# A change to a kernel

A Trainium2 kernel in raw Bass. Each change is traced through the code before it is run; then its result is given, and at the end why.

## The inputs

From the reference program:

~~~python
kernel_name = 'mk_conv_preact_d4_conv_nchw64_r2_b1ac08'
~~~

The reference program's inputs, by name, type and shape:

~~~text
x: float32 [32, 32, 56, 56]
L0_conv_W: float32 [56, 56]
L1_conv_spatial_weight: float32 [25]
L2_conv_w: float32 [1, 1, 3]
L3_conv_temperature: float32 [4, 1, 1]
L3_conv_w_qkv: float32 [160, 32]
L3_conv_w_dw3: float32 [160, 1, 3, 3]
L3_conv_w_dw5: float32 [160, 1, 5, 5]
L3_conv_w_dw7: float32 [160, 1, 7, 7]
L3_conv_w_fuse: float32 [160, 480]
L3_conv_b_fuse: float32 [160]
L3_conv_w_proj: float32 [32, 32]
~~~

## The kernel

This version passes the check below. Parts that the changes do not touch are left out, as marked.

~~~python
from contextlib import ExitStack
from itertools import chain
import numpy as np
import concourse.bass as bass
from concourse import mybir
B, C, H, W = 32, 32, 56, 56
N = H * W
P = 128
TB = P // C
T = B // TB
CS = C // 2
UB = P // CS
# ... lines 13 to 20 left out
NF = 4
SEG = N // NF
TC = 112
NM = SEG // TC
EPS_GN = 1e-5
NWD = 5
NP = 4
ARENA = 48400
def network(n):
    stages, p = [], 1
    while p < n:
        k = p
        while k >= 1:
            pieces, full = [], n // (2 * p)
            rem, base = n - full * 2 * p, full * 2 * p
# ... lines 36 to 56 left out
def pair_views(buf, piece, unit):
    base, nb, sb, j0, ng, sg, w, d = piece
# ... lines 59 to 72 left out
def packed_view(buf, at, piece, unit):
    _, nb, sb, _, ng, sg, w, _ = piece
    r = buf[:, at * unit:(at + size(piece)) * unit]
    if sg == 0:
        return r if sb == 0 else r.rearrange("p (b k) -> p b k", b=nb)
    if sb == 0:
        return r.rearrange("p (g k) -> p g k", g=ng)
    return r.rearrange("p (b g k) -> p b g k", b=nb, g=ng)
def placed(stages):
    out, at = [], 0
    for pieces in stages:
        rows, here = [], 0
        for piece in pieces:
# ... lines 86 to 90 left out
def in_lots(stages):
    out = []
    for rows in stages:
        first, second = [], []
        for piece, at in rows:
            base, nb, sb, j0, ng, sg, w, d = piece
# ... lines 97 to 100 left out
            elif sb == 0 and base == 0:
                if sg == 0:
                    second.append((piece, at))
                else:
                    most = 512 // w
                    first.append(((base, nb, sb, j0, most, sg, w, d), at))
                    if ng > most:
                        second.append(((base, nb, sb, j0 + most * sg, ng - most, sg, w, d), at + most * w))
            elif base >= BIG:
                second.append((piece, at))
            else:
                most = BIG // sb
                first.append(((base, min(nb, most), sb, j0, ng, sg, w, d), at))
                if nb > most:
                    second.append(((base + most * sb, nb - most, sb, j0, ng, sg, w, d), at + most * ng * w))
        out.append((first, second))
    return out
def touched(lot):
    base = set()
    for (at, nb, sb, j0, ng, sg, w, d), _ in lot:
        for b in range(nb):
            for g in range(ng):
                for i in range(w):
                    low = at + b * sb + j0 + g * sg + i
                    base |= {low, low + d}
    return base
BIG = 2048
ROW_NET, ROW_PAIRS = placed(network(N))
ROW_LOTS = in_lots([rows for _, rows, _ in ROW_NET])
LAST_LEVEL = next(q for q, (_, rows, _) in enumerate(ROW_NET) if rows[0][0][7] == BIG)
# ... lines 131 to 134 left out
for q, (first, second) in enumerate(ROW_LOTS):
    assert sum(size(x) for x, _ in first + second) == ROW_NET[q][2]
# ... lines 137 to 139 left out
IMG_NET, IMG_PAIRS = placed(network(H))
TMP = max(max(n for _, _, n in ROW_NET), W * max(n for _, _, n in IMG_NET))
# ... lines 142 to 144 left out
def program(nc, x, wdct_t, keep, ident_in, same_batch, same_head, shifts, sw, gate_w, temp,
            wqkv, dw3, dw5, dw7, fuse_t, bias_in, proj_t, out):
    f32, u8 = mybir.dt.float32, mybir.dt.uint8
    ALU, ACT, AX = mybir.AluOpType, mybir.ActivationFunctionType, mybir.AxisListType
    ctx = ExitStack()
    with ctx:
# ... lines 151 to 161 left out
        row_masks = nc.dram_tensor("row_masks", (T, P, ROW_PAIRS), u8).ap()
        img_masks = nc.dram_tensor("img_masks", (U * 2, P, IMG_PAIRS * W), u8).ap()
# ... lines 164 to 168 left out
        xpad_u = xpad.rearrange("(u b c) n -> u b c n", b=UB, c=C)
        def sb(name, shape, dt=f32):
            return ctx.enter_context(nc.sbuf_tensor(name, shape, dt))
        arena = sb("arena", [P, ARENA])
        masks = sb("masks", [P, 4, TMP], u8)
        ident = sb("ident", [P, P])
        head1 = sb("head1", [P, P])
# ... lines 176 to 181 stand in the diff
        stats = sb("stats", [P, 7, 6])
        psum = ctx.enter_context(nc.psum_tensor("psum", [P, 8, 512], f32))
        def take(state, cols):
            at = state[0]
            state[0] += cols
            assert state[0] <= ARENA, state
            return arena[:, at:at + cols]
        sems = {}
        early = ctx.enter_context(ExitStack())
        def sem(name, scope=ctx):
            if name not in sems:
                sems[name] = scope.enter_context(nc.semaphore(name))
            return sems[name]
        round_done = sem("round_done")
        go = {n: sem("go_" + n) for n in ("pe", "act", "dve", "pool")}
        def end_round(eng, name):
            eng.drain().then_inc(round_done, 1)
            eng.wait_ge(go[name], 1)
            eng.sem_clear(go[name])
        def close_round(sp, used, names=("pe", "act", "dve", "pool")):
# ... lines 202 to 213 left out
        s_const, s_rows, s_imgw, s_img, s_ydct = (sem(n, early) for n in (
            "s_const", "s_rows", "s_imgw", "s_img", "s_ydct"))
        s_chain, s_sq_in, s_sq_out = sem("s_chain", early), sem("s_sq_in", early), sem("s_sq_out", early)
        s_dct1, s_dct1c, s_dct2, s_dct2c = (sem(n, early) for n in ("s_dct1", "s_dct1c", "s_dct2", "s_dct2c"))
        s_taps, s_wmm, s_wcp = sem("s_taps", early), sem("s_wmm", early), sem("s_wcp", early)
        s_zero, s_norm = sem("s_zero", early), sem("s_norm", early)
        setup_sems = [s_const, s_rows, s_imgw, s_img, s_ydct, s_chain, s_sq_in, s_sq_out,
                      s_dct1, s_dct1c, s_dct2, s_dct2c, s_taps, s_wmm, s_wcp, s_zero, s_norm]
        st = [0]
# ... lines 223 to 235 left out
        keep_sb = masks[:, 0, 0:2 * 8 * W].rearrange("p (c i j) -> p c i j", c=2, i=8)
# ... lines 237 to 243 left out
        def setup_sync(sp):
            for dst, src in ((ident[:, :], ident_in), (ones4, same_batch), (head1[:, :], same_head), (wdct[0:H, :], wdct_t),
# ... lines 246 to 248 left out
            for g, (c0, cn) in enumerate(parts):
# ... lines 250 to 254 left out
            for g, (c0, cn) in enumerate(parts):
# ... lines 256 to 273 left out
        def setup_vector(dve):
# ... lines 275 to 285 left out
            link(last)
            link(nc.vector.bn_aggr(small[0:NI, 0:2], stats[0:NI].rearrange("p a b -> p (a b)")))
            nc.vector.tensor_scalar_add(small[0:NI, 2:3], small[0:NI, 1:2], EPS_GN).then_inc(s_sq_in, 1)
            dve.wait_ge(s_sq_out, 1)
            link(nc.vector.reciprocal(small[0:NI, 4:5], small[0:NI, 3:4]))
            newton(link, small[0:NI, 4:5], small[0:NI, 2:3], small[0:NI, 5:6])
# ... lines 292 to 297 stand in the diff
                nc.vector.tensor_scalar_mul(diag[:, k, :], ident[:, :], swc[:, k:k + 1])
            link(nc.vector.tensor_scalar_mul(convm[:, :], shf[:, 0, :], gwc[:, 0:1]))
            for j in (1, 2):
                link(nc.vector.scalar_tensor_tensor(out=convm[:, :], in0=shf[:, j, :], scalar=gwc[:, j:j + 1],
                                                    in1=convm[:, :], op0=ALU.mult, op1=ALU.add))
            for size_, col, j in ((7, 34, 2), (5, 9, 1), (3, 0, 0)):
                edge = (7 - size_) // 2
                for g, (_, cn) in enumerate(parts):
# ... lines 306 to 324 left out
            for i in range(8):
                dve.wait_ge(s_dct2, i + 1)
                nc.vector.copy_predicated(yimg[0:H, 8 * i:8 * i + 8, :], keep_sb[0:H, i // 4, :, :],
                                          psum[0:H, 4 + i % 4, 0:448].rearrange("p (i j) -> p i j", j=W)).then_inc(s_dct2c, 1)
        def setup_scalar(act):
            act.wait_ge(s_sq_in, 1)
            nc.scalar.activation(small[0:NI, 3:4], small[0:NI, 2:3], ACT.Sqrt).then_inc(s_sq_out, 1)
            for i in range(8):
                act.wait_ge(s_dct1, i + 1)
                nc.scalar.activation(imgt[0:H, 8 * i:8 * i + 8, :],
                                     psum[0:H, i % 4, 0:448].rearrange("p (i j) -> p i j", j=W), ACT.Copy).then_inc(s_dct1c, 1)
            for g in range(NG):
                act.wait_ge(s_wmm, g + 1)
                nc.scalar.activation(wt[:, g, :], psum[:, g % 4, 0:O], ACT.Copy).then_inc(s_wcp, 1)
        def setup_tensor(pe):
            pe.wait_ge(s_const, 16 * CONSTS)
            pe.wait_ge(s_img, 32)
            for i in range(8):
                if i >= 4:
                    pe.wait_ge(s_dct1c, i - 3)
                for a in range(8):
                    last = nc.tensor.matmul(psum[0:H, i % 4, a * W:(a + 1) * W], imgs[0:H, 8 * i + a, :],
                                            wdct[0:H, :], start=True, stop=True)
                last.then_inc(s_dct1, 1)
            for i in range(8):
# ... lines 350 to 352 left out
                for a in range(8):
                    last = nc.tensor.matmul(psum[0:H, 4 + i % 4, a * W:(a + 1) * W], imgt[0:H, 8 * i + a, :],
# ... lines 355 to 357 left out
            for g in range(NG):
# ... lines 359 to 361 left out
                for j in range(4):
                    dx = 4 * (g % 2) + j
                    if dx < 7:
                        for q, (_, cn) in enumerate(parts):
# ... lines 366 to 370 left out
        a_x, a_y, a_st3, a_stp = sem("a_x", early), sem("a_y", early), sem("a_st3", early), sem("a_stp", early)
        a_ch, a_sqi, a_sqo, a_norm = sem("a_ch", early), sem("a_sqi", early), sem("a_sqo", early), sem("a_norm", early)
        a_sq, a_n2, a_n2e, a_nrm, a_nt = sem("a_sq", early), sem("a_n2", early), sem("a_n2e", early), sem("a_nrm", early), sem("a_nt", early)
        a_wide, a_rt, a_rni, a_sp = sem("a_wide", early), sem("a_rt", early), sem("a_rni", early), sem("a_sp", early)
        a_g0, a_q, a_pr, a_dot, a_s, a_g, a_acc, a_half = (sem(n, early) for n in (
            "a_g0", "a_q", "a_pr", "a_dot", "a_s", "a_g", "a_acc", "a_half"))
        a_yv, a_yc, a_e, a_x3, a_xp = sem("a_yv", early), sem("a_yc", early), sem("a_e", early), sem("a_x3", early), sem("a_xp", early)
        a_sems = [a_x, a_y, a_st3, a_stp, a_ch, a_sqi, a_sqo, a_norm, a_sq, a_n2, a_n2e, a_nrm, a_nt, a_wide, a_rt,
                  a_rni, a_sp, a_g0, a_q, a_pr, a_dot, a_s, a_g, a_acc, a_half, a_yv, a_yc, a_e, a_x3, a_xp]
        st = [a_free]
# ... lines 381 to 404 left out
        a_init_done = sem("a_init")
# ... lines 406 to 445 left out
        def a_end_vector(chain, k):
# ... lines 447 to 466 left out
            chain.normalise(xpi, x).then_inc(a_xp, 1)
            yield
        def a_start_vector(chain, k):
# ... lines 470 to 478 left out
            chain.normalise(xi[k], x).then_inc(a_norm, 1)
# ... lines 480 to 550 left out
        def a_spread_scalar(act):
            for v, out_ in ((nr, wide[0]), (nt, wide[1])):
                nc.scalar.activation(out_, v.unsqueeze(2).to_broadcast([TC, NB * TB, C]), ACT.Copy).then_inc(a_wide, 1)
            for i in range(7):
                act.wait_ge(a_rt, i + 1)
                nc.scalar.activation(rni[:, 8 * i:8 * i + 8, :],
                                     psum[:, i, 0:448].rearrange("p (h w) -> p h w", w=W), ACT.Copy).then_inc(a_rni, 1)
# ... lines 558 to 560 left out
        def a_end_scalar(act):
            a_root_scalar(act, 1)
            act.wait_ge(a_yc, 1)
            nc.scalar.activation(small[:, 13:14], gatep, ACT.Exp, scale=-1.0).then_inc(a_e, 1)
            a_root_scalar(act, 2)
        def a_start_scalar(act, k, norms, taps):
# ... lines 567 to 572 left out
            nc.scalar.activation(n2, n2p, ACT.Copy).then_inc(a_n2e, 1)
# ... lines 574 to 648 left out
        def a_round_vector(dve, k, ends, starts):
            steps = Chain(dve)
            def beside():
# ... lines 652 to 666 left out
        b_in, b_out, b_mst = sem("b_in"), sem("b_out"), [sem(f"b_mst{i}") for i in range(4)]
        b_cp, b_mk, b_hi, b_xp = sem("b_cp"), sem("b_mk"), sem("b_hi"), sem("b_xp")
        b_sems = [*b_mst, b_cp, b_mk, b_hi, b_xp]
        st = [0]
# ... lines 671 to 683 left out
        def b_sync(sp, u, beside, more):
            count = [0] * 4
            for d in range(2):
                for s, (at, _, n) in enumerate(IMG_NET):
                    q = d * SI + s
                    sp.wait_ge(b_mk, q + 1)
                    sp.dma_start(img_masks[2 * u + d, :, at * W:(at + n) * W], masks[:, q % 4, 0:n * W]).then_inc(b_mst[q % 4], 16)
# ... lines 691 to 724 left out
        def b_scalar(act, beside):
            act.wait_ge(b_in, 16 * UB)
            nc.scalar.activation(img3(bk[0]), bini, ACT.Copy).then_inc(b_cp, 1)
            for d in range(2):
                if d == 1:
                    act.wait_ge(b_hi, SI)
                    act.wait_ge(b_cp, SI + 1)
                    nc.scalar.activation(img3(bk[0]), turned(bk[SI % 2]), ACT.Copy).then_inc(b_cp, 1)
# ... lines 733 to 750 left out
            nc.scalar.activation(bxi, turned(bk[SI % 2]), ACT.Copy).then_inc(b_xp, 1)
# ... lines 752 to 772 left out
        st = [0]
# ... lines 774 to 778 left out
        vtmp = take(st, TMP)
        WS_AT = st[0]
        SLOTS = 4
        SR = len(ROW_NET)
        def word(b, w):
            return pay[b].rearrange("p (n w) -> p n w", w=NP)[:, :, w]
        c_in, c_mm, c_ev = [sem("c_in0"), sem("c_in1")], sem("c_mm"), sem("c_ev")
# ... lines 786 to 790 left out
        st = [WS_AT]
        cx = [[take(st, CSPAN).rearrange("p (h w) -> p h w", w=WP) for _ in range(TB)] for _ in range(2)]
        xpad_tb = xpad.rearrange("(t b c) n -> t b c n", b=TB, c=C)
        def c_sync(sp, t, chunks, pace):
# ... lines 795 to 802 left out
            for i in range(2, len(chunks)):
                for _ in range(NWD * pace):
# ... lines 805 to 807 left out
        def c_tensor(pe, chunks):
            n = 0
            for i in range(len(chunks)):
                pe.wait_ge(c_in[i % 2], 16 * 4 * TB * (i // 2 + 1))
                for w in range(NWD):
                    if n >= C_BANKS:
                        pe.wait_ge(c_ev, n + 1 - C_BANKS)
                    for g in range(NG):
                        y0, x0 = g // 2, 4 * (g % 2)
                        for b in range(TB):
                            last = nc.tensor.matmul(psum[C * b:C * b + C, n % C_BANKS, 0:CROWS * W],
# ... lines 819 to 823 left out
        def c_scalar(act, b, chunks, pace, free=None):
            n = 0
            for _ in range(2 * pace):
# ... lines 827 to 829 left out
            for r in chunks:
                for w in range(NWD):
                    dst = vrow[b] if w == NP else word(b, w)
                    act.wait_ge(c_mm, n + 1)
                    nc.scalar.activation(dst[:, 448 * r:448 * r + 448], psum[:, n % C_BANKS, 0:448],
                                         ACT.Identity, bias=bias[:, w:w + 1]).then_inc(c_ev, 1)
                    n += 1
                    for _ in range(pace):
                        yield
        d_vcp, d_vlo, d_vhi, d_mk = sem("d_vcp"), sem("d_vlo"), sem("d_vhi"), sem("d_mk")
        d_cp, d_lo, d_hi = ([sem(f"d_{n}{k}") for k in range(2)] for n in ("cp", "lo", "hi"))
        d_mst = [sem(f"d_mst{i}") for i in range(4)]
        d_sems = [d_vcp, d_vlo, d_vhi, d_mk, *d_cp, *d_lo, *d_hi, *d_mst]
# ... lines 843 to 854 stand in the diff
            here = LOT_AT[q >= LAST_LEVEL][k]
            for piece, at in ROW_LOTS[q][k]:
                yield piece, at, here
                here += size(piece)
        def wide_mask(q, piece, at):
            n = size(piece)
            return pmask.bitcast(mybir.dt.uint32)[:, at:at + n].unsqueeze(2).to_broadcast([P, n, NP])
        def d_sync(sp, t, beside, slots=SLOTS):
            count = [0] * 4
            for q, (at, _, n) in enumerate(ROW_NET):
                sp.wait_ge(d_mcp, q + 1)
                sp.dma_start(row_masks[t, :, at:at + n], masks[:, q % 4, 0:n]).then_inc(d_mst[q % 4], 16)
                count[q % 4] += 1
                if q:
                    for _ in range(slots):
                        next(beside, None)
            for _ in beside:
                pass
            for i in range(4):
                sp.wait_ge(d_mst[i], 16 * count[i])
        def d_scalar(act, b, beside, slots=SLOTS):
            def keep_v(q):
                if q:
                    act.wait_ge(d_vhi, q)
                for piece, at in ROW_NET[q][1]:
                    last = nc.scalar.activation(packed_view(vtmp, at, piece, 1), pair_views(vrow[b], piece, 1)[0],
                                                ACT.Copy)
                last.then_inc(d_vcp, 1)
            def keep_pay(q, k):
# ... lines 884 to 887 left out
                for piece, _, here in lot_rows(q, k):
                    last = nc.scalar.activation(packed_view(ptmp, here, piece, NP), pair_views(pay[b], piece, NP)[0],
                                                ACT.Copy)
# ... lines 891 to 893 left out
            for s in range(SR):
                mask_copy(act, s)
                keep_pay(s, 1)
                if s + 1 < SR:
                    keep_v(s + 1)
                    keep_pay(s + 1, 0)
                for _ in range(slots):
                    next(beside, None)
            for _ in beside:
                pass
        def d_vector(dve, b, beside, slots=SLOTS):
            def compare(q):
# ... lines 906 to 909 left out
                for piece, at in ROW_NET[q][1]:
                    last = nc.vector.tensor_tensor(packed_view(pmask, at, piece, 1),
                                                   packed_view(vtmp, at, piece, 1), pair_views(vrow[b], piece, 1)[1],
                                                   ALU.is_gt)
                last.then_inc(d_mk, 1)
            def lower_v(q):
                for piece, at in ROW_NET[q][1]:
                    lo, hi = pair_views(vrow[b], piece, 1)
                    last = nc.vector.tensor_tensor(lo, packed_view(vtmp, at, piece, 1), hi, ALU.min)
# ... lines 919 to 925 left out
            def lower(q, k):
                dve.wait_ge(d_cp[k], q + 1)
                if k == 0:
                    dve.wait_ge(d_mcp, q + 1)
# ... lines 930 to 955 left out
        s_pos, s_pay = sem("s_pos"), sem("s_pay")
        p_st, p_ix, p_gat, p_out, p_done = ([sem(f"p_st{x}") for x in range(NX)], [sem(f"p_ix{k}") for k in range(2)], [sem(f"p_gat{k}") for k in range(2)],
                                            [sem(f"p_out{k}") for k in range(2)], sem("p_done"))
# ... lines 959 to 962 left out
        st = [WS_AT + 8448]
# ... lines 964 to 998 left out
        def s_vector(dve, x):
            dve.wait_ge(s_pos, 1)
            for q in range(SR):
# ... lines 1002 to 1020 left out
                dve.wait_ge(d_mcp, q + 1)
# ... lines 1022 to 1032 left out
            dve.wait_ge(d_hi[0], SR)
# ... lines 1034 to 1067 left out
        E_ROOT, E_RECIP, E_SCALE, E_TR, E_SEG, E_SEGS, E_OUT, E_NEXT = 8, 14, 16, 24, 8, 40, 76, 68
        E_LAST = E_NEXT + E_OUT + 12
        E_NAMES = ("ssq", "rt", "rn", "sc", "tr", "trc", "a", "am", "ex", "p", "o", "oc", "st", "ch")
        es = {n: sem("e_" + n) for n in E_NAMES}
        e_sems = list(es.values())
        hs = {n: sem("h_" + n) for n in E_NAMES}
        h_ld = sem("h_ld")
        h_sems = [*hs.values(), h_ld]
        st = [WS_AT]
# ... lines 1077 to 1083 left out
        K_GROUPS = [[divmod(4 * i + j, NM) for j in range(4)] for i in range(NM)]
        Q_GROUPS = [(0, 1, 2, 3), (4, 5, 6)]
        TRS = len(K_GROUPS) + NF * len(Q_GROUPS) + NF
# ... lines 1087 to 1097 left out
        class Pace:
            def __init__(self):
                self.at = 0
            def to(self, slot):
                while self.at < slot:
                    self.at += 1
                    yield
        def padded(steps, slots):
            at = 0
            for _ in steps:
                at += 1
                yield
            assert at <= slots
            for _ in range(slots - at):
                yield
# ... lines 1113 to 1122 left out
        E_SLOTS = E_LAST + 4
        def e_sync(sp, t, e=es):
            pace = Pace()
# ... lines 1126 to 1129 left out
        def e_scalar(act, b, e=es):
            pace = Pace()
            def keys(a, g):
                n = TRS * a + g
                act.wait_ge(e["tr"], n + 1)
                nc.scalar.activation(ekt[0:TC, 4 * g:4 * g + 4, :],
                                     psum[0:TC, n % 2, 0:512].rearrange("p (a m) -> p a m", m=P),
                                     ACT.Copy).then_inc(e["trc"], 1)
            def queries(a, f, g):
                n = TRS * a + Q_AT[f] + g
                act.wait_ge(e["tr"], n + 1)
                if g == 0 and NF * a + f >= 2:
                    act.wait_ge(e["a"], NF * a + f - 1)
                m = Q_GROUPS[g]
                nc.scalar.activation(eqt[f % 2][0:TC, m[0]:m[-1] + 1, :],
                                     psum[0:TC, n % 2, 0:P * len(m)].rearrange("p (a m) -> p a m", m=P),
                                     ACT.Copy).then_inc(e["trc"], 1)
            def weights(a, f):
# ... lines 1148 to 1151 left out
                nc.scalar.activation(ept[:, 4 * f:4 * f + 4, :],
                                     psum[:, n % 2, :].rearrange("p (a m) -> p a m", m=P),
                                     ACT.Copy).then_inc(e["trc"], 1)
            for a in range(2):
                base = E_NEXT * a
                for n in range(2 * NF):
# ... lines 1158 to 1161 left out
                    if n or a:
                        act.wait_ge(e["ssq"], 2 * NF * a + n)
# ... lines 1164 to 1166 left out
                act.wait_ge(e["ssq"], 2 * NF * (a + 1))
                nc.scalar.activation(rt_c, ss_c, ACT.Sqrt).then_inc(e["rt"], 1)
                if a:
                    for n in range(8):
                        yield from pace.to(base + E_ROOT + n)
                        act.wait_ge(e["o"], n + 1)
                        nc.scalar.activation(out1_segment(b, True, n // 2)[:, 392 * (n % 2):392 * (n % 2) + 392],
                                             psum[:, 2 + n % 2, 0:392], ACT.Copy).then_inc(e["oc"], 1)
                for n in range(2 * NF):
                    yield from pace.to(base + E_SCALE + n)
                    i, f = 1 - n // NF, n % NF
# ... lines 1178 to 1180 left out
                    ins = nc.scalar.activation(v, v, ACT.Copy, scale=rn_c[:, n:n + 1])
                    if f == NF - 1:
                        ins.then_inc(e["sc"], 1)
                for g in range(len(K_GROUPS)):
                    yield from pace.to(base + E_TR + g)
                    keys(a, g)
                for f in range(2):
                    for g in range(2):
                        yield from pace.to(base + E_TR + len(K_GROUPS) + 2 * f + g)
                        queries(a, f, g)
                for f in range(NF):
                    n = NF * a + f
                    yield from pace.to(base + E_SEGS + E_SEG * f)
# ... lines 1194 to 1196 left out
                    nc.scalar.activation(eam[n % 2], eam[n % 2], ACT.Exp, scale=tempc[:, 0:1]).then_inc(e["ex"], 1)
                    if f + 2 < NF:
                        for g in range(2):
                            yield from pace.to(base + E_SEGS + E_SEG * f + 1 + g)
                            queries(a, f + 2, g)
            yield from pace.to(E_NEXT + E_SEGS + E_SEG * NF)
            weights(1, NF - 1)
            yield from pace.to(E_LAST + 4)
        def e_vector(dve, b, e=es):
            pace = Pace()
            done = [0]
            def link(ins):
                done[0] += 1
                ins.then_inc(e["ch"], 1)
                dve.wait_ge(e["ch"], done[0])
            for a in range(2):
                base = E_NEXT * a
                yield from pace.to(base + E_RECIP)
                dve.wait_ge(e["rt"], a + 1)
                link(nc.vector.tensor_scalar_max(rt_c, rt_c, 1e-12))
                link(nc.vector.reciprocal(rn_c, rt_c))
                newton(link, rn_c, ss_c, sp_c)
                nc.vector.tensor_scalar_min(rn_c, rn_c, 1e12).then_inc(e["rn"], 1)
                for f in range(NF):
                    n = NF * a + f
                    w = eam[n % 2]
                    yield from pace.to(base + E_SEGS + E_SEG * f)
                    dve.wait_ge(e["a"], n + 1)
                    if n >= 2:
                        dve.wait_ge(e["tr"], TRS * ((n - 2) // NF) + P_AT[(n - 2) % NF] + 1)
                    w3 = w.rearrange("p (a m) -> p a m", m=P)
                    nc.vector.tensor_tensor(w3, psum[:, 2 + n % 2, :].rearrange("p (a m) -> p a m", m=P), heads,
                                            ALU.mult).then_inc(e["am"], 1)
                    yield from pace.to(base + E_SEGS + E_SEG * f + E_SEG - 2)
                    dve.wait_ge(e["ex"], n + 1)
                    link(nc.vector.tensor_tensor(w3, w3, heads, ALU.mult))
                    link(nc.vector.tensor_reduce(small[:, 48:49], w, AX.X, ALU.add))
                    link(nc.vector.tensor_scalar_add(small[:, 49:50], small[:, 48:49], 1.0))
                    link(nc.vector.reciprocal(small[:, 50:51], small[:, 49:50]))
                    nc.vector.tensor_scalar_mul(w, w, small[:, 50:51]).then_inc(e["p"], 1)
            dve.wait_ge(e["oc"], 8)
            for n in range(8):
                yield from pace.to(E_NEXT + E_OUT + n)
                dve.wait_ge(e["o"], 9 + n)
                f, h = n // 2, n % 2
                nc.vector.tensor_tensor(segment(eo, False, f)[:, 392 * h:392 * h + 392], psum[:, 2 + n % 2, 0:392],
                                        out1_segment(b, False, f)[:, 392 * h:392 * h + 392],
# ... lines 1244 to 1249 stand in the diff
                    n = count[0]
                    if n >= 2:
                        pe.wait_ge(e["trc"], n - 1)
                    for j, (f, m) in enumerate(blocks):
                        last = nc.tensor.transpose(psum[0:TC, n % 2, P * j:P * j + P],
# ... lines 1255 to 1263 stand in the diff
                    if n >= 2:
                        pe.wait_ge(e["am"], n - 1)
                    for m in range(NM):
# ... lines 1267 to 1285 stand in the diff
                    pe.wait_ge(e["trc"], m - 1)
                    for g in range(NF):
                        last = nc.tensor.transpose(psum[:, m % 2, P * g:P * g + P],
# ... lines 1289 to 1297 stand in the diff
                        last = nc.tensor.matmul(psum[:, 2 + n % 2, 0:392], ept[:, 4 * f + g, :],
# ... lines 1299 to 1304 stand in the diff
        f_cp = [sem("f_cp0"), sem("f_cp1")]
        f_lo = [sem("f_lo0"), sem("f_lo1")]
        f_hi = [sem("f_hi0"), sem("f_hi1")]
        f_x, f_add, f_turn = sem("f_x"), sem("f_add"), sem("f_turn")
        f_sems = [*f_cp, *f_lo, *f_hi, f_x, f_add, f_turn]
        st = [NWD * N + NP * (N + LOT_TMP)]
        more_masks = take(st, TMP).bitcast(u8).rearrange("p (i n) -> p i n", i=4)
        fm = [[masks[:, 2 * w, :], masks[:, 2 * w + 1, :], more_masks[:, 2 * w, :], more_masks[:, 2 * w + 1, :]]
# ... lines 1313 to 1332 left out
        def back_scalar(act, net, unit, bufs, tmps, ready, q0=0):
            for i, (_, rows, _) in enumerate(reversed(net)):
                q = q0 + i
                for w in range(2):
# ... lines 1337 to 1340 left out
                    for piece, at in rows:
                        last = nc.scalar.activation(packed_view(tmps[w], at, piece, unit),
                                                    pair_views(bufs[w], piece, unit)[0], ACT.Copy)
                    last.then_inc(f_cp[w], 1)
        def back_vector(dve, net, unit, bufs, tmps, q0=0):
            for i, (_, rows, _) in enumerate(reversed(net)):
                q = q0 + i
                for w in range(2):
                    dve.wait_ge(f_cp[w], q + 1)
                    dve.wait_ge(f_mld[w][q % 4], 16 * (q // 4 + 1))
                    for piece, at in rows:
                        lo, hi = pair_views(bufs[w], piece, unit)
                        last = nc.vector.copy_predicated(lo, packed_view(fm[w][q % 4], at, piece, unit), hi)
                    last.then_inc(f_lo[w], 1)
                for w in range(2):
                    dve.wait_ge(f_lo[w], q + 1)
                    for piece, at in rows:
                        lo, hi = pair_views(bufs[w], piece, unit)
                        last = nc.vector.copy_predicated(hi, packed_view(fm[w][q % 4], at, piece, unit),
                                                         packed_view(tmps[w], at, piece, unit))
                    last.then_inc(f_hi[w], 1)
# ... lines 1362 to 1368 stand in the diff
        u_x3 = [*uws, vrow[1]]
# ... lines 1370 to 1380 stand in the diff
        def tile_of(w):
            return uw.rearrange("p (n w) -> p n w", w=NP)[:, :, w]
        def u_first_sync(sp):
            pace = Pace()
            for w in range(NP):
                if w >= 2:
                    yield from pace.to(8 + 12 * w)
                    sp.wait_ge(u_in, w - 1)
                sp.dma_start(uws[w % 2], prod_t[U_TILES[0][w]]).then_inc(u_ld[w], 16)
        def u_first_scalar(act):
            pace = Pace()
            for w in range(NP):
                yield from pace.to(14 + 12 * w)
                act.wait_ge(u_ld[w], 16)
                nc.scalar.activation(tile_of(w), uws[w % 2], ACT.Copy).then_inc(u_in, 1)
# ... lines 1396 to 1405 stand in the diff
                    for _ in beside:
                        pass
                    for w in range(3):
                        sp.dma_start(u_x3[w], x3_t[U_TILES[r][w]]).then_inc(u_x[w], 16)
                    if r == 0:
                        for w in range(NP):
                            sp.dma_start(u_late[w], prod_t[U_TILES[1][w]]).then_inc(u_ld[w], 16)
                    else:
                        g_load(sp, 0)
            for w in range(NP):
                sp.wait_ge(u_ev, 7 * (w + 1))
                for b in range(TB):
                    sp.dma_start(rd_t[U_TILES[r][w], b, 0:CS], u_pr[w % 2][C * b:C * b + CS, :]).then_inc(u_rst[w % 2], 16)
                sp.wait_ge(u_add, 7 * (w + 1))
                for b in range(TB):
                    sp.dma_start(out_t[U_TILES[r][w], b, CS:C], u_x3[w % 3][C * b + CS:C * b + C, :]).then_inc(u_ost, 16)
                if w == 0:
                    sp.wait_ge(u_ost, 16 * TB)
                    sp.dma_start(u_x3[0], x3_t[U_TILES[r][3]]).then_inc(u_x[0], 16)
            for i in range(2):
                sp.wait_ge(u_rst[i], 16 * 2 * TB)
            sp.wait_ge(u_ost, 16 * NP * TB)
            if r == 0:
# ... lines 1429 to 1441 stand in the diff
                    act.wait_ge(u_hi[k], i)
                    if q == LAST_LEVEL - 1 or k == 0:
                        act.wait_ge(u_hi[1 - k], i)
                for piece, _, here in lot_rows(q, k):
# ... lines 1446 to 1466 stand in the diff
            for _ in beside:
                pass
            for n in range(7 * NP):
                w, i = n // 7, n % 7
                act.wait_ge(u_mm, n + 1)
                if w >= 2 and i == 0:
                    act.wait_ge(u_rst[w % 2], 16 * TB)
# ... lines 1474 to 1485 stand in the diff
                        last = nc.vector.copy_predicated(lo, mask, hi)
                return last
            for i in range(SR):
                dve.wait_ge(u_mk, i + 1)
                for k in (1, 0):
                    dve.wait_ge(u_cp[k], i + 1)
                    move(i, k, 0).then_inc(u_lo[k], 1)
                    next(beside, None)
                    dve.wait_ge(u_lo[k], i + 1)
                    move(i, k, 1).then_inc(u_hi[k], 1)
                    next(beside, None)
                for _ in range(4, slots):
                    next(beside, None)
            for _ in beside:
                pass
            for n in range(7 * NP):
                w, i = n // 7, n % 7
                if i == 0:
                    dve.wait_ge(u_x[w % 3], 16 * (w // 3 + 1))
                dve.wait_ge(u_ev, n + 1)
# ... lines 1506 to 1512 stand in the diff
                w, i = n // 7, n % 7
                if n >= 8:
                    pe.wait_ge(u_ev, n - 7)
                nc.tensor.matmul(psum[:, n % 8, 0:448], projm[:, :], tile_of(w)[:, 448 * i:448 * i + 448],
                                 start=True, stop=True).then_inc(u_mm, 1)
        g_ld = [sem("g_ld0"), sem("g_ld1")]
        st = [0]
        gin = [take(st, N) for _ in range(2)]
        gx = [take(st, N) for _ in range(2)]
        st = [NWD * N]
        gw = [[take(st, N) for _ in range(2)] for _ in range(2)]
        gtmp = [take(st, TMP) for _ in range(2)]
# ... lines 1525 to 1538 left out
        def g_sync(sp, r, more):
            for q, _ in enumerate(back_masks(sp, g_order(r))):
# ... lines 1541 to 1558 left out
        def g_scalar(act):
            for w in range(2):
                act.wait_ge(g_ld[w], 16 * UB)
                nc.scalar.activation(img3(gw[0][w]), turned(gin[w]), ACT.Copy).then_inc(f_turn, 1)
            back_scalar(act, IMG_NET, W, gw[0], gtmp, lambda a, w: a.wait_ge(f_turn, w + 1))
            for w in range(2):
                act.wait_ge(f_hi[w], SI)
                nc.scalar.activation(img3(gw[1][w]), turned(gw[0][w]), ACT.Copy).then_inc(f_turn, 1)
# ... lines 1567 to 1581 left out
        def _(sp):
# ... lines 1583 to 1615 left out
            close_round(sp, e_sems + h_sems + u_sems + [*p_st, p_done], LONG)
            sp.sem_inc(go["pool"], 1)
            u_sync(sp, 1, iter(()))
            close_round(sp, u_sems)
# ... lines 1620 to 1649 left out
        def _(act):
# ... lines 1651 to 1662 left out
            b_scalar(act, iter(()))
# ... lines 1664 to 1667 left out
            s_scalar(act, 0, c_scalar(act, 1, CHUNKS, SLOTS))
            end_round(act, "act")
            s_scalar(act, 1, c_scalar(act, 0, CHUNKS, SLOTS, p_st[0]))
            end_round(act, "act")
            d_scalar(act, 0, c_scalar(act, 1, CHUNKS, SLOTS, p_st[1]))
            end_round(act, "act")
            with act.Fori(0, (T - 4) // 2):
                for k in range(2):
                    d_scalar(act, 1 - k, chain(e_scalar(act, k), c_scalar(act, k, CHUNKS, SLOTS)))
                    end_round(act, "act")
            d_scalar(act, 1, chain(padded(e_scalar(act, 0), E_SLOTS + 8), h_load_scalar(act),
                                   padded(e_scalar(act, 0, hs), E_SLOTS), u_first_scalar(act)), 5)
            end_round(act, "act")
            u_scalar(act, 0, chain(padded(e_scalar(act, 1), E_SLOTS + 8), h_load_scalar(act), e_scalar(act, 1, hs)), 5)
            end_round(act, "act")
            u_scalar(act, 1, iter(()))
# ... lines 1684 to 1688 left out
        def _(dve):
# ... lines 1690 to 1693 left out
            for _ in a_start_vector(Chain(dve), 0):
                pass
# ... lines 1696 to 1701 left out
            for _ in a_end_vector(Chain(dve), (T - 1) % 2):
                pass
# ... lines 1704 to 1708 left out
                s_vector(dve, x)
                end_round(dve, "dve")
            d_vector(dve, 0, iter(()))
            end_round(dve, "dve")
            with dve.Fori(0, (T - 4) // 2):
                for k in range(2):
                    d_vector(dve, 1 - k, e_vector(dve, k))
# ... lines 1716 to 1724 stand in the diff
                end_round(dve, "dve")
        @block.tensor
        def _(pe):
            setup_tensor(pe)
            end_round(pe, "pe")
            end_round(pe, "pe")
            for part in range(4):
# ... lines 1732 to 1739 left out
            end_round(pe, "pe")
            end_round(pe, "pe")
            for u in range(1, U):
                c_tensor(pe, C_FIRST[u])
                end_round(pe, "pe")
            for _ in range(3):
                c_tensor(pe, CHUNKS)
# ... lines 1747 to 1763 stand in the diff
def kernel(**inputs):
    import concourse.bacc as _bacc
    from concourse.bass_utils import run_bass_kernel_spmd as _run
    f = {k: np.asarray(v) for k, v in inputs.items()}
    rows = np.arange(P)
    xs = np.bitwise_xor(np.arange(H), 2).astype(np.float64)
    dist = np.sqrt(xs[:, None] + xs[None, :])
# ... lines 1771 to 1802 left out
~~~

## The check

Each version is built for the chip and then run in the instruction-level simulator with its race detector on. The run must end, and the outputs must be finite and agree with the reference within bounds. A version can fail by a data race, a semaphore race, a deadlock, NaN or inf, wrong values, a read of memory that it has not written, or a refusal by the build. The simulator fills memory that was never written with NaN and refuses most reads of bytes that still belong to an earlier tile.

## Change 1, to the kernel above

~~~diff
--- before.py
+++ after.py
@@ -176,6 +176,7 @@
         convm = sb("convm", [P, P])
         wt = sb("wt", [P, NG, O])
         projm = sb("projm", [P, P])
+        weigh = sb("weigh", [P, NP, P], mybir.dt.bfloat16)
         bias = sb("bias", [P, NWD])
         tempc = sb("tempc", [P, 1])
         small = sb("small", [P, 64])
@@ -292,6 +293,8 @@
             nc.vector.tensor_scalar(rows2[0:NI, :], rows2[0:NI, :], small[0:NI, 0:1], small[0:NI, 4:5],
                                     ALU.subtract, ALU.mult).then_inc(s_norm, 1)
             dve.wait_ge(s_const, 16 * CONSTS)
+            for w in range(NP):
+                nc.vector.tensor_scalar_mul(weigh[:, w, :], ident[:, :], float(2 ** max(1, 8 * w)))
             nc.vector.tensor_copy(masks[0:H, 0, 0:2 * 8 * W], keep_f[0:H])
             link(nc.vector.tensor_scalar_mul(swc, swc, 0.5))
             for k in range(25):
@@ -843,12 +846,13 @@
         pmask = psum[:, 4:8, :].rearrange("p k n -> p (k n)")
         d_mcp = sem("d_mcp")
         d_sems.append(d_mcp)
+        ONE8 = 0x38
         def mask_copy(act, q):
             act.wait_ge(d_mk, q + 1)
             if q >= 4:
                 act.wait_ge(d_mst[q % 4], 16 * (q // 4))
             n = ROW_NET[q][2]
-            nc.scalar.activation(masks[:, q % 4, 0:n], pmask[:, 0:n], ACT.Copy).then_inc(d_mcp, 1)
+            nc.scalar.activation(masks[:, q % 4, 0:n], pmask[:, 0:n], ACT.Copy, scale=float(ONE8)).then_inc(d_mcp, 1)
         def bits(at, piece):
             return packed_view(pmask.bitcast(mybir.dt.uint32), at, piece, 1)
         def lot_rows(q, k):
@@ -1244,6 +1248,7 @@
                                         ALU.mult).then_inc(e["oc"], 1)
         def e_tensor(pe, b, e=es):
             kt = ekt.rearrange("p (f m) c -> p f m c", m=NM)
+            pace = Pace()
             for a in range(2):
                 count = [TRS * a]
                 def turn(i, blocks):
@@ -1255,9 +1260,6 @@
                                                    pay_segment(b, a, i, f)[:, TC * m:TC * m + TC], ident[:, :])
                     last.then_inc(e["tr"], 1)
                     count[0] += 1
-                def queries(f):
-                    for ms in Q_GROUPS:
-                        turn(0, [(f, m) for m in ms])
                 def scores(f):
                     n = NF * a + f
                     pe.wait_ge(e["trc"], TRS * a + Q_AT[f] + 2)
@@ -1267,19 +1269,30 @@
                         last = nc.tensor.matmul(psum[:, 2 + n % 2, :], eqt[f % 2][0:TC, m, :],
                                                 kt[0:TC, :, m, :], start=(m == 0), stop=(m == NM - 1))
                     last.then_inc(e["a"], 1)
-                pe.wait_ge(e["sc"], 2 * a + 1)
-                for blocks in K_GROUPS:
+                base = E_NEXT * a
+                for g, blocks in enumerate(K_GROUPS):
+                    yield from pace.to(base + E_TR + g - 1)
+                    if g == 0:
+                        pe.wait_ge(e["sc"], 2 * a + 1)
                     turn(1, blocks)
-                pe.wait_ge(e["sc"], 2 * a + 2)
-                queries(0)
-                queries(1)
+                for f in range(2):
+                    for g, ms in enumerate(Q_GROUPS):
+                        yield from pace.to(base + E_TR + len(K_GROUPS) + 2 * f + g - 1)
+                        if f == 0 and g == 0:
+                            pe.wait_ge(e["sc"], 2 * a + 2)
+                        turn(0, [(f, m) for m in ms])
+                yield from pace.to(base + E_SEGS - 4)
                 scores(0)
                 for f in range(NF):
                     n = NF * a + f
+                    yield from pace.to(base + E_SEGS + E_SEG * f - 1)
                     if f + 1 < NF:
                         scores(f + 1)
                     if f + 2 < NF:
-                        queries(f + 2)
+                        for g, ms in enumerate(Q_GROUPS):
+                            yield from pace.to(base + E_SEGS + E_SEG * f + g)
+                            turn(0, [(f + 2, m) for m in ms])
+                    yield from pace.to(base + E_SEGS + E_SEG * (f + 1) - 1)
                     pe.wait_ge(e["p"], n + 1)
                     m = count[0]
                     assert m == TRS * a + P_AT[f]
@@ -1289,9 +1302,11 @@
                                                    eam[n % 2][:, P * g:P * g + P], ident[:, :])
                     last.then_inc(e["tr"], 1)
                     count[0] += 1
-                pe.wait_ge(e["trc"], TRS * (a + 1))
                 for n in range(8):
                     f, h = n // 2, n % 2
+                    yield from pace.to(base + E_OUT - 1 + n)
+                    if n == 0:
+                        pe.wait_ge(e["trc"], TRS * (a + 1))
                     if 8 * a + n >= 2:
                         pe.wait_ge(e["oc"], 8 * a + n - 1)
                     for g in range(NF):
@@ -1299,6 +1314,7 @@
                                                 segment(vrow[b], a == 0, g)[:, 392 * h:392 * h + 392],
                                                 start=(g == 0), stop=(g == NF - 1))
                     last.then_inc(e["o"], 1)
+            yield from pace.to(E_LAST - 2)
             pe.wait_ge(e["oc"], 16)
         f_st = [sem("f_st0"), sem("f_st1")]
         f_mld = [[sem(f"f_mld{w}{i}") for i in range(4)] for w in range(2)]
@@ -1362,7 +1378,9 @@
         st = [NWD * N]
         uw = take(st, NP * N)
         utmp = take(st, NP * LOT_TMP)
-        um = [take(st, TMP).bitcast(u8) for _ in range(3)]
+        raw = [masks, take(st, TMP).bitcast(u8).rearrange("p (w n) -> p w n", w=NP)]
+        um = [take(st, TMP) for _ in range(2)]
+        WEAVE = psum[:, 4:8, :].rearrange("p k n -> p (k n)")
         assert st[0] <= WS_AT
         uws = [arena[:, WS_AT + N * i:WS_AT + N * (i + 1)] for i in range(2)]
         u_late = [pay[1][:, N * w:N * (w + 1)] for w in range(NP)]
@@ -1370,11 +1388,11 @@
         u_pr = [utmp[:, 0:N], utmp[:, N:2 * N]]
         u_ld, u_in = [sem(f"u_ld{w}") for w in range(NP)], sem("u_in")
         u_first_sems = [*u_ld, u_in]
-        u_raw, u_mk = sem("u_raw"), sem("u_mk")
+        u_raw, u_wv, u_mk = [sem("u_raw0"), sem("u_raw1")], sem("u_wv"), sem("u_mk")
         u_cp, u_lo, u_hi = ([sem(f"u_{n}{k}") for k in range(2)] for n in ("cp", "lo", "hi"))
         u_mm, u_ev, u_add = sem("u_mm"), sem("u_ev"), sem("u_add")
         u_x, u_rst, u_ost = [sem(f"u_x{i}") for i in range(3)], [sem(f"u_rst{i}") for i in range(2)], sem("u_ost")
-        u_sems = [*u_ld, u_in, u_raw, u_mk, *u_cp, *u_lo, *u_hi, u_mm, u_ev, u_add, *u_x, *u_rst, u_ost]
+        u_sems = [*u_ld, u_in, *u_raw, u_wv, u_mk, *u_cp, *u_lo, *u_hi, u_mm, u_ev, u_add, *u_x, *u_rst, u_ost]
         U_TILES = [[0, 1, 2, 3], [4, 5, 6, 7]]
         rd_t = rd.rearrange("(t b c) n -> t b c n", b=TB, c=C)
         out_t = out.rearrange("(t b c) n -> t b c n", b=TB, c=C)
@@ -1396,10 +1414,10 @@
         def u_sync(sp, r, beside, slots=SLOTS, late=60):
             for i in range(SR):
                 at, _, n = ROW_NET[SR - 1 - i]
-                if i:
-                    sp.wait_ge(u_mk, i)
+                if i >= 2:
+                    sp.wait_ge(u_wv, i - 1)
                 for w in range(NP):
-                    sp.dma_start(masks[:, w, 0:n], row_masks[U_TILES[r][w], :, at:at + n]).then_inc(u_raw, 16)
+                    sp.dma_start(raw[i % 2][:, w, 0:n], row_masks[U_TILES[r][w], :, at:at + n]).then_inc(u_raw[i % 2], 16)
                 for _ in range(slots):
                     next(beside, None)
                 if i == late:
@@ -1429,13 +1447,13 @@
                 for w in range(NP):
                     sp.wait_ge(u_ld[w], 16)
         def u_scalar(act, r, beside, slots=SLOTS):
-            def braid(i):
-                act.wait_ge(u_raw, 16 * NP * (i + 1))
-                if i >= 3:
-                    act.wait_ge(u_hi[0], i - 2)
+            def words(i):
+                act.wait_ge(u_wv, i + 1)
+                if i >= 2:
+                    act.wait_ge(u_hi[0], i - 1)
+                    act.wait_ge(u_hi[1], i - 1)
                 n = ROW_NET[SR - 1 - i][2]
-                nc.scalar.activation(um[i % 3][:, 0:NP * n].rearrange("p (n w) -> p w n", w=NP), masks[:, :, 0:n],
-                                     ACT.Copy).then_inc(u_mk, 1)
+                nc.scalar.activation(um[i % 2][:, 0:n].bitcast(mybir.dt.int32), WEAVE[:, 0:n], ACT.Copy).then_inc(u_mk, 1)
             def keep(i, k):
                 q = SR - 1 - i
                 if i:
@@ -1446,21 +1464,13 @@
                     last = nc.scalar.activation(packed_view(utmp, here, piece, NP), pair_views(uw, piece, NP)[0],
                                                 ACT.Copy)
                 last.then_inc(u_cp[k], 1)
-            braid(0)
-            if r:
-                for w in range(NP):
-                    last = nc.scalar.activation(tile_of(w), u_late[w], ACT.Copy)
-                last.then_inc(u_in, 1)
-                act.wait_ge(u_in, 1)
+            words(0)
             keep(0, 1)
             keep(0, 0)
-            braid(1)
             for i in range(SR):
                 if i + 1 < SR:
+                    words(i + 1)
                     keep(i + 1, 1)
-                if i + 2 < SR:
-                    braid(i + 2)
-                if i + 1 < SR:
                     keep(i + 1, 0)
                 for _ in range(slots):
                     next(beside, None)
@@ -1474,12 +1484,12 @@
                     act.wait_ge(u_add, 7 * (w - 1))
                 nc.scalar.activation(u_pr[w % 2][:, 448 * i:448 * i + 448], psum[:, n % 8, 0:448],
                                      ACT.Copy).then_inc(u_ev, 1)
-        def u_vector(dve, beside, slots=SLOTS):
+        def u_vector(dve, r, beside, slots=SLOTS):
             def move(i, k, side):
                 q = SR - 1 - i
                 for piece, at, here in lot_rows(q, k):
                     lo, hi = pair_views(uw, piece, NP)
-                    mask = packed_view(um[i % 3], at, piece, NP)
+                    mask = packed_view(um[i % 2].bitcast(u8), at, piece, NP)
                     if side:
                         last = nc.vector.copy_predicated(hi, mask, packed_view(utmp, here, piece, NP))
                     else:
@@ -1506,7 +1516,30 @@
                 c = slice(448 * i, 448 * i + 448)
                 nc.vector.tensor_tensor(u_x3[w % 3][:, c], u_x3[w % 3][:, c], u_pr[w % 2][:, c],
                                         ALU.add).then_inc(u_add, 1)
-        def u_tensor(pe):
+                if r == 0 and i == 6:
+                    dve.wait_ge(u_ld[w], 16)
+                    dve.wait_ge(u_mm, 7 * (w + 1))
+                    nc.vector.tensor_copy(tile_of(w), u_late[w])
+        def u_tensor(pe, r, beside, slots=SLOTS):
+            def weave(i):
+                pe.wait_ge(u_raw[i % 2], 16 * NP * (i // 2 + 1))
+                if i:
+                    pe.wait_ge(u_mk, i)
+                n = ROW_NET[SR - 1 - i][2]
+                for c in range(0, n, 512):
+                    for w in range(NP):
+                        last = nc.tensor.matmul(WEAVE[:, c:min(c + 512, n)], weigh[:, w, :],
+                                                raw[i % 2][:, w, c:min(c + 512, n)].bitcast(mybir.dt.float8e4),
+                                                start=(w == 0), stop=(w == NP - 1))
+                last.then_inc(u_wv, 1)
+            weave(0)
+            for i in range(SR):
+                if i + 1 < SR:
+                    weave(i + 1)
+                for _ in range(slots):
+                    next(beside, None)
+            for _ in beside:
+                pass
             pe.wait_ge(u_hi[0], SR)
             pe.wait_ge(u_hi[1], SR)
             for n in range(7 * NP):
@@ -1716,9 +1749,9 @@
                     end_round(dve, "dve")
             d_vector(dve, 1, chain(padded(e_vector(dve, 0), E_SLOTS + 8), e_vector(dve, 0, hs)), 5)
             end_round(dve, "dve")
-            u_vector(dve, chain(padded(e_vector(dve, 1), E_SLOTS + 8), e_vector(dve, 1, hs)), 5)
+            u_vector(dve, 0, chain(padded(e_vector(dve, 1), E_SLOTS + 8), e_vector(dve, 1, hs)), 5)
             end_round(dve, "dve")
-            u_vector(dve, iter(()))
+            u_vector(dve, 1, iter(()))
             end_round(dve, "dve")
             with dve.Fori(0, GR):
                 g_vector(dve)
@@ -1747,17 +1780,16 @@
                 end_round(pe, "pe")
             with pe.Fori(0, (T - 4) // 2):
                 for k in range(2):
-                    e_tensor(pe, k)
+                    for _ in e_tensor(pe, k):
+                        pass
                     c_tensor(pe, CHUNKS)
                     end_round(pe, "pe")
-            for b in range(2):
-                e_tensor(pe, b)
-                e_tensor(pe, b, hs)
-                if b == 0:
-                    end_round(pe, "pe")
-            u_tensor(pe)
+            for _ in chain(e_tensor(pe, 0), e_tensor(pe, 0, hs)):
+                pass
             end_round(pe, "pe")
-            u_tensor(pe)
+            u_tensor(pe, 0, chain(padded(e_tensor(pe, 1), E_SLOTS + 8), e_tensor(pe, 1, hs)), 5)
+            end_round(pe, "pe")
+            u_tensor(pe, 1, iter(()))
             end_round(pe, "pe")
             with pe.Fori(0, GR):
                 end_round(pe, "pe")
~~~

### Trace

1. The diff in order.
 - `weigh` [128, 4, 128] bf16 is allocated.
 - `setup_vector` fills it with 2, 2^8, 2^16 and 2^24 times `ident`.
 - `mask_copy` gains `scale=56` into `masks`, hence into `row_masks`.
 - `e_tensor` becomes a paced generator over banks 0-3, with sems `sc`, `trc`, `am`, `p`, `oc`.
 - `um` goes from three u8 buffers to two fp32 ones. `raw` is `masks` plus one TMP buffer. `WEAVE` is banks 4-7.
 - `u_raw` splits in two and `u_wv` is new.
 - `u_sync` waits on `u_wv`.
 - `braid` becomes `words`, and the `u_late` copies leave ScalarE.
 - `u_vector` reads `um[i % 2]` as bytes and copies `u_late` when r == 0.
 - `u_tensor` gains `weave`. The callers change to match.

2. SBUF space. The largest row stage has at most 3136/2 = 1568 pairs, and the image side gives 28*56 = 1568, so TMP is 1568. Arena 193600, masks 6272, and four [P, P] tensors 2048 make 201920. `wt` has 14 groups; O, read as 5*32 = 160, gives 8960, so 210880. `bias` 20, `tempc` 4, `small` 256 and `stats` 168 give 211328. `weigh` adds 1024, giving 212352. The Trainium skill's SBUF page gives about 208 KiB usable, which is 212992. A few hundred bytes remain, and rounding small tensors to 32 bytes costs at most 64. In the arena, 1 + 2 TMP buffers replace 3, so `assert st[0] <= WS_AT` is unaffected.

3. Number format. Byte 0x38 as fp8 e4 is sign 0, exponent 7, mantissa 0, which is 1.0 at bias 7. A compare gives 1.0 or 0.0, the scale gives 56 or 0, and both fit u8. Would the old readers mind 56? Visible readers of the row masks only predicate on them. `wide_mask` reads `pmask` itself, which is unscaled. The s-round scalar code is left out, but its vector side waits on `d_mcp`, which in the printed code only `mask_copy` raises.

4. Exactness. The sum is at most 2 + 256 + 65536 + 2^24 = 16842754. Above 2^24 fp32 steps by 2, and every term is even, so the sum is exact. That explains `max(1, 8 * w)`. As little-endian int32 the bytes are 2, 1, 1, 1, each nonzero exactly when its mask is set. All four weights are powers of two and exact in bf16. Byte 4*j + w matches `packed_view(..., NP)` over the bitcast.

5. Matmul legality. Chunks at 0, 512, 1024, 1536 fall in banks 4, 5, 6, 7, the last with 32 columns at n = 1568. `start=(w == 0)` clears only its own bank, and chunks do not share one. Both operands are non-fp32: bf16 stationary and fp8 moving. The Trainium skill does not say whether such a mix is refused; no printed rule forbids it. Output is fp32 in PSUM. `words` reads PSUM on ScalarE and writes int32 to SBUF, which is allowed.

6. WEAVE handoff. `weave(0)` needs `u_raw[0] >= 64`. `weave(1)` needs `u_raw[1] >= 64` and `u_mk >= 1`, so `words(0)` has finished reading. `words(i)` waits `u_wv >= i + 1`. At i = 40, weave needs `u_raw[0] >= 64*21` and `u_mk >= 40`. PE and ScalarE never hold banks 4-7 together. VectorE's e work touches banks 2 and 3 only.

7. Raw loads. SP at i = 2 waits `u_wv >= 1`, so buffer 0 was consumed. Load i + 2 on one parity starts only after weave(i), which needed the full count of load i. A count cannot be met by increments of a later load.

8. `um` reuse. `words(2)` waits `u_hi[0] >= 1` and `u_hi[1] >= 1`, so both lots of step 0 are complete. `words(i + 1)` needs moves of i - 1, whose keeps and words are already issued. There is no cycle.

9. Pacing of `e_tensor`, the main deadlock suspect, since PE is now gated by weaves. ScalarE slot 5i lies behind `words(i + 1)`, hence behind PE slots below 5i. So a PE operation must not need a ScalarE slot of a later group of five.
 - K turns: PE slot 23 + g needs `keys(g - 2)` at 22 + g, and `sc` at slot 19.
 - Query turns: slot 30 + j needs a slot 29 + j copy, and `sc` at slot 23.
 - Segment f: the second query turn at 41 + 8f needs, at f = 1, the previous weights at 40 + 8f. The P turn at 47 + 8f needs `p` from VectorE slot 46 + 8f.
 - Outputs: slot 75 + n needs `oc` from 74 + n. In the second half (a = 1) 143 + n needs VectorE slot 142 + n, and VectorE's own 144 + n needs PE 143 + n.
 Every dependency points at least one slot back.

10. VectorE slots 5i to 5i+2 precede ScalarE slot 5i. They need `ex`, `rt` or `a` from six or more slots earlier, `tr` or `oc` from nine or more slots earlier, or `o` from PE one slot earlier. PE slot 5i is gated only by `words(i)`, before ScalarE slot 5(i - 1). No loop closes.

11. SP. Weave(i + 1) needs raw i + 1, so SP slots below 5(i + 1). The old `braid(i + 2)` made ScalarE need slots below 5(i + 2), so ScalarE's demand is looser. PE's gate is new. When SP drains `beside` at `late`, PE must have reached its last output at slot 168 + 150 = 318. The value of `late` for r = 0 is left out. Older constraints already need 64 (VectorE slot 319 needs `keep(63, 0)`, which stood behind `braid(64)`), and 64 or more leaves PE free. So PE's gate asks no more of `late` than before.

12. Padding: `e_tensor` yields 154 slots, below 168, and the hs chain ends at 322, below 5*78 = 390. Plain rounds exhaust the generator. PE's `end_round` count stays the same.

13. Moved `u_late` copies. At i == 6, VectorE waits `u_ld[w] >= 16` and `u_mm >= 7(w + 1)`, so PE has finished with `tile_of(w)`. PE may be reading `tile_of(w + 1)`, whose words interleave at stride 4 with those written, so bytes are disjoint. `pay[1]` is loaded after the e work drained. Round 1 `keep` follows the `end_round` drain, so dropping `u_in` there loses nothing.

14. Final projection: bank 4 at n = 4 follows `u_hi == SR`, which follows the last `u_mk`. Banks 0-3 follow `oc >= 16` and the `trc` wait.

15. Weighing. No printed line gives a fault. The riskiest new access is PE's write of WEAVE against ScalarE's read, closed by `pe.wait_ge(u_mk, i)`. Residual risks are the unseen `late`, the SBUF margin and the operand mix. The forecast is a pass.

Verdict before the run: it passes the check (chance of passing: 77 in 100).

### Result

The version passed the check. It also gave the right result on a Trainium2 chip.

## Why change 1 passed

A near version deadlocked:

~~~text
DeadlockException: Deadlock detected!
simulate(): machine quiescent with 21 timeline(s) still parked — deadlock:
  Core 0: PE waits for ACT, ACT waits for PE.
  The program has branches, so an instruction said to be still to come may never run.
  Core 0: PE is stuck at I-62992 (Matmult, kernel.py:1313): e_oc (Sem204) is 4 and must be >= 5. ACT I-31929 (Activation, kernel.py:1177) would add 1, but comes 5 instructions after I-31921, where ACT is stuck; 11 more instructions would add to it.
[cut]
~~~

From that version to this one:

~~~diff
--- before.py
+++ after.py
@@ -1305,5 +1305,5 @@
                 for n in range(8):
                     f, h = n // 2, n % 2
-                    yield from pace.to(base + E_SEGS + E_SEG * NF + 1 + n)
+                    yield from pace.to(base + E_OUT - 1 + n)
                     if n == 0:
                         pe.wait_ge(e["trc"], TRS * (a + 1))
~~~

The easiest place to break was the pacing of `e_tensor`, because PE now runs weaves and attention work in one in-order stream. ScalarE slot 5i follows `words(i + 1)`, which waits for `weave(i + 1)`. PE issues that weave just before its own slot 5i. The rule, from the code: no PE slot may wait for a ScalarE slot in a later group of five.

Output n on PE waits `pe.wait_ge(e["oc"], 8 * a + n - 1)`. In half a = 0, n = 6 needs the fifth copy, made by ScalarE at slot 68 + 8 + 4 = 80. The line `yield from pace.to(base + E_OUT - 1 + n)` puts that matmul at slot 81, after `weave(17)`, so the copy can run.

The near version used `base + E_SEGS + E_SEG * NF + 1 + n`, which is slot 79, before `weave(17)`. ScalarE needs `words(17)` before slot 80, and `words(17)` needs that weave. The message fits: `e_oc` is 4 and must be >= 5. One increment plus "11 more" makes the 12 still due of 16. The copy stands 5 instructions after the one where ACT is stuck. The message does not name the semaphore ACT waits on; it is likely `u_wv`, in `act.wait_ge(u_wv, i + 1)`.

The trace in hindsight. Step 9 decided it: it states the group-of-five rule and finds "slot 75 + n needs `oc` from 74 + n".

Three false statements found, all harmless.
- Step 4 gives the largest sum as 16842754. 2 + 256 + 65536 + 2^24 is 16843010, which is 0x01010102; it is even too, so the exactness argument stands.
- Step 10 says "`ex`, `rt` or `a` from six or more slots earlier". `scores(0)` sits at base + 36 and VectorE uses it at base + 40, four slots.
- Step 10 also says "gated only by `words(i)`". `weave` also waits on `u_raw`.

Guesses or left-out lines: O = 160 in step 2, the weights slot in step 9, the timing of `rt` in step 10, and `late` in step 11. `h_load_scalar`, whose yields are not printed, was not weighed. The pass and the chip run settle the operand mix, the SBUF fit and `late`.

To carry over. When paced work is merged into an engine's in-order stream that also feeds a handoff to another engine, check each wait against the group boundary: the awaited slot must not lie behind a handoff that the waiting engine issues later.
